# Clearing the score stacks with on-chip memsets, splitting the first group's stack loads in half, and rescheduling the LayerNorm statistics

A Trainium2 kernel in raw Bass, reviewed for correctness before it was run.

## The reference

~~~python
import numpy as np
import jax
import jax.numpy as jnp
def _softmax(x, axis=-1):
    return jax.nn.softmax(x, axis=axis)
def _gelu(x):
    return jax.nn.gelu(x, approximate=True)
def _silu(x):
    return jax.nn.silu(x)
def _sigmoid(x):
    return jax.nn.sigmoid(x)
def _layernorm(x, axis=-1, eps=1e-05):
    m = jnp.mean(x, axis=axis, keepdims=True)
    v = jnp.var(x, axis=axis, keepdims=True)
    return (x - m) / jnp.sqrt(v + eps)
def _scatter_add(tgt, idx, src, axis=0):
    return tgt.at[idx].add(src)
def _segment_sum(src, seg, n):
    return jax.ops.segment_sum(src, seg, n)
kernel_name = 'mk_xattn_ffn_d1_seqx_r8_4ef74f'
def setup_inputs(seed: int=0):
    np.random.seed(seed)
    _w = jnp.asarray
    def _rec_inputs():
        import jax
        import jax.numpy as jnp
        _rk = jax.random.key(seed)
        x = -0.0002928 + 1 * jax.random.normal(jax.random.fold_in(_rk, 1), (32, 128, 128), jnp.float32)
        _lenS = 128 - jax.random.randint(jax.random.fold_in(_rk, 7), (32,), 0, max(1, 128 // 4) + 1, jnp.int32)
        _lenS2 = 128 - jax.random.randint(jax.random.fold_in(_rk, 8), (32,), 0, max(1, 128 // 4) + 1, jnp.int32)
        _ctx_1024P = jax.random.normal(jax.random.fold_in(_rk, 11), (32, 16, 128), jnp.float32)
        _ctx_1024c = jax.random.dirichlet(jax.random.fold_in(_rk, 511), 0.3 * jnp.ones((16,), jnp.float32), (32, 128))
        _ctx_1024t = jnp.einsum('bsk,bkd->bsd', _ctx_1024c, _ctx_1024P)
        _ctx_1024t = _ctx_1024t * jax.lax.rsqrt(jnp.mean(jnp.square(_ctx_1024t)) + 1e-12) * 0.953939
        ctx_1024 = -1.39393e-06 + 0.999914 * (_ctx_1024t + 0.3 * jax.random.normal(jax.random.fold_in(_rk, 611), (32, 128, 128), jnp.float32))
        _validS = jnp.arange(128)[None, :] < _lenS[:, None]
        _validS2 = jnp.arange(128)[None, :] < _lenS2[:, None]
        _causal = jnp.tril(jnp.ones((128, 128), dtype=bool))
        mask_BxS2_bf1 = jnp.ones((32, 128), dtype=bool)
        return (x, ctx_1024, mask_BxS2_bf1)
    x, ctx_1024, mask_BxS2_bf1 = _rec_inputs()
    def _L0_xattn_setup():
        import jax, jax.numpy as jnp
        import numpy as np
        B, TQ, TKV, C, H = (2, 256, 256, 128, 16)
        HD = C // H
        key = jax.random.key(seed)
        k1, k2, k3, k4, k5 = jax.random.split(key, 5)
        scale = 0.02
        return {'x_q': jax.random.normal(k1, (B, TQ, C), jnp.float32), 'x_kv': jax.random.normal(k2, (B, TKV, C), jnp.float32), 'q_tok_mask': jnp.ones((B, TQ), dtype=bool), 'kv_tok_mask': jnp.ones((B, TKV), dtype=bool), 'Wq': jax.random.normal(k3, (C, C), jnp.float32) * scale, 'Wkv': jax.random.normal(k4, (2 * C, C), jnp.float32) * scale, 'Wc': jax.random.normal(k5, (C, C), jnp.float32) * scale}
    _L0_xattn_all = _L0_xattn_setup()
    _L0_xattn_in = {k: v for k, v in _L0_xattn_all.items() if k in ('Wq', 'Wkv', 'Wc')}
    del _L0_xattn_all
    def _L0_ffn_setup():
        import jax, jax.numpy as jnp
        import numpy as np
        D = 128
        F = 512
        E = 8
        K = 2
        B, S = (4, 256)
        key = jax.random.key(seed)
        ks = jax.random.split(key, 6)
        scale_in = 1.0 / np.sqrt(D)
        scale_mid = 1.0 / np.sqrt(F)
        return {'x': jax.random.normal(ks[0], (B, S, D), dtype=jnp.float32), 'router_w': jax.random.normal(ks[1], (E, D), dtype=jnp.float32) * scale_in, 'w1': jax.random.normal(ks[2], (E, F, D), dtype=jnp.float32) * scale_in, 'b1': jax.random.normal(ks[3], (E, F), dtype=jnp.float32) * 0.01, 'w2': jax.random.normal(ks[4], (E, D, F), dtype=jnp.float32) * scale_mid, 'b2': jax.random.normal(ks[5], (E, D), dtype=jnp.float32) * 0.01}
    _L0_ffn_all = _L0_ffn_setup()
    _L0_ffn_in = {k: v for k, v in _L0_ffn_all.items() if k in ('router_w', 'w1', 'b1', 'w2', 'b2')}
    del _L0_ffn_all
    return {'x': x, 'ctx_1024': ctx_1024, 'mask_BxS2_bf1': mask_BxS2_bf1, 'L0_xattn_Wq': _L0_xattn_in['Wq'], 'L0_xattn_Wkv': _L0_xattn_in['Wkv'], 'L0_xattn_Wc': _L0_xattn_in['Wc'], 'L0_ffn_router_w': _L0_ffn_in['router_w'], 'L0_ffn_w1': _L0_ffn_in['w1'], 'L0_ffn_b1': _L0_ffn_in['b1'], 'L0_ffn_w2': _L0_ffn_in['w2'], 'L0_ffn_b2': _L0_ffn_in['b2']}
def reference(x, ctx_1024, mask_BxS2_bf1, L0_xattn_Wq, L0_xattn_Wkv, L0_xattn_Wc, L0_ffn_router_w, L0_ffn_w1, L0_ffn_b1, L0_ffn_w2, L0_ffn_b2):
    import jax
    import jax.numpy as jnp
    def _L0_xattn_ref(x_q, x_kv, q_tok_mask, kv_tok_mask, Wq, Wkv, Wc):
        import jax, jax.numpy as jnp
        import numpy as np
        B, TQ, TKV, C, H = (2, 256, 256, 128, 16)
        HD = C // H
        b, tq, c = x_q.shape
        tkv = x_kv.shape[1]
        q = (x_q @ Wq.T).reshape(b, tq, H, HD).transpose(0, 2, 1, 3)
        kv = x_kv @ Wkv.T
        k, v = (kv[..., :c], kv[..., c:])
        k = k.reshape(b, tkv, H, HD).transpose(0, 2, 1, 3)
        v = v.reshape(b, tkv, H, HD).transpose(0, 2, 1, 3)
        scores = jnp.einsum('bhqd,bhkd->bhqk', q, k) / jnp.sqrt(jnp.float32(HD))
        mask = (q_tok_mask[:, :, None] & kv_tok_mask[:, None, :])[:, None]
        scores = jnp.where(mask, scores, jnp.float32(-1000000000.0))
        att = jax.nn.softmax(scores, axis=-1)
        y = jnp.einsum('bhqk,bhkd->bhqd', att, v)
        y = y.transpose(0, 2, 1, 3).reshape(b, tq, c)
        return y @ Wc.T
    def _L0_ffn_ref(x, router_w, w1, b1, w2, b2):
        import jax, jax.numpy as jnp
        import numpy as np
        D = 128
        F = 512
        E = 8
        K = 2
        B, S = (4, 256)
        orig_shape = x.shape
        xf = x.reshape(-1, D)
        logits = jnp.einsum('td,ed->te', xf, router_w)
        top_vals, top_idx = jax.lax.top_k(logits, K)
        probs = jax.nn.softmax(top_vals, axis=-1)
        out = jnp.zeros_like(xf)
        for e in range(E):
            w = jnp.sum(jnp.where(top_idx == e, probs, 0.0), axis=-1)
            h = jax.nn.gelu(jnp.einsum('td,fd->tf', xf, w1[e]) + b1[e], approximate=False)
            y = jnp.einsum('tf,df->td', h, w2[e]) + b2[e]
            out = out + w[:, None] * y
        return out.reshape(orig_shape)
    x = x + _L0_xattn_ref(_layernorm(x, axis=-1), ctx_1024, mask_BxS2_bf1, mask_BxS2_bf1, L0_xattn_Wq, L0_xattn_Wkv, L0_xattn_Wc)
    x = x + _L0_ffn_ref(_layernorm(x, axis=-1), L0_ffn_router_w, L0_ffn_w1, L0_ffn_b1, L0_ffn_w2, L0_ffn_b2)
    return x
_drawn_inputs = setup_inputs
def setup_inputs(seed=0):
    import zlib
    import numpy as np
    out = dict(_drawn_inputs(seed))
    spreads = {}
    factors = {'L0_xattn_Wq': 18.569, 'L0_ffn_b1': 8.0, 'L0_ffn_b2': 8.0}
    for name, (base, spread) in spreads.items():
        noise = np.random.default_rng([zlib.crc32(name.encode()), seed]).standard_normal(out[name].shape)
        drawn = base * np.exp(spread * noise) if base else spread * noise
        out[name] = jnp.asarray(drawn.astype(out[name].dtype))
    for name, factor in factors.items():
        out[name] = (out[name] * factor).astype(out[name].dtype)
    return out
~~~

## The kernel before

This version passed the check below.

Parts that the change does not touch are left out, as marked.

~~~python
import math
from contextlib import ExitStack
import concourse.bass as bass
from concourse import mybir
F32 = mybir.dt.float32
BF16 = mybir.dt.bfloat16
U8 = mybir.dt.uint8
I32 = mybir.dt.int32
U32 = mybir.dt.uint32
ALU = mybir.AluOpType
ACT = mybir.ActivationFunctionType
AX = mybir.AxisListType
P = 128
BATCH, SEQ, D = 32, 128, 128
HEADS = 16
HD = D // HEADS
PAIRS = HEADS // 2
GB = 4
GROUPS = BATCH // GB
GT = GB * SEQ
EPS = 1e-5
EXPERTS, FF = 8, 512
FC = FF // P
HALF = P // 2
SLOT = 2 * HD
SIDE_ROW = 6 * SLOT
SHIFT_ROW = SIDE_ROW + 3
ROWS = SIDE_ROW + 6
Q_PARTS = (0, 0, 1, 1, 0, 2)
K_PARTS = (0, 1, 0, 1, 2, 0)
SLOTS = 8
SIDE = 6
PART_DMAS = len(Q_PARTS)
UNITS = HEADS // 4
LAG = 3
LAST_SLOT = BATCH + LAG + 1
ROUND = BATCH // GB
RR = 3
ROUTE_AT = 2 * GB + 1
SENDS = {1: 1, 2: 2, 3: 3, 4: 2}
SENDS_LAST = {0: 3, 1: 3, 2: 2}
RING = 3
TOKENS = BATCH * SEQ
TOPK = 2
REGION = TOKENS + P
ROW = D + 2
TILES = TOKENS * TOPK // P + EXPERTS - 1
FIRST_ROUNDS = 6
FIRST_BATCHES = FIRST_ROUNDS * GB
FIRST = FIRST_BATCHES * SEQ * TOPK // P - EXPERTS
REST = TILES - FIRST
OLD_TILES = FIRST + EXPERTS + 7
FIRST_GROUPS = FIRST_BATCHES // GB
FOUND_AT = OLD_TILES + 3
TRING = 12
WRING = 6
AHEAD = 2
BULK = 8
PADS_AT = 24
LAST_SENDS_AT = 8
DROPPED = 2 * TOKENS + 1
VW = 16
WIDE = D + EXPERTS
XT_AT = GB + 1
PROJ = P
GAP_STEP = 13
PICKED_STEP = 12
RANKS_STEP = 14
ROUTE_STEPS = 20
PAD_CONSTS = 5
FIRST_STEPS = 20
PADS_STEP = FIRST_STEPS + 2
TABLE_STEPS = FIRST_STEPS + 30
def bf16_parts(value):
    import numpy as np
    rest, parts = np.float32(value), []
    for _ in range(3):
        bits = np.array(rest, np.float32).view(np.uint32)
        top = np.array((int(bits) & 0xFFFF0000), np.uint32).view(np.float32)
        parts.append(float(top))
        rest = np.float32(rest - top)
    return parts
def xattn_ffn(nc, x, ctx_t, mask, mask_t, wq_t, wkv_t, wc_t, router_t, w1_t, b1, w2_t, b2, out):
    stack = ExitStack()
    with stack:
        def sb(name, shape, dt=F32):
            return stack.enter_context(nc.sbuf_tensor(name, shape, dt))
        def ps(name, shape, dt=F32):
            return stack.enter_context(nc.psum_tensor(name, shape, dt))
        def sem(name):
            return stack.enter_context(nc.semaphore(name))
# ... lines 92 to 104 left out
        ident_wide = sb("ident_wide", [P, WIDE])
        wc_sb, ident = wc_wide[:, 0:D], ident_wide[:, 0:P]
        ident_b = sb("ident_b", [P, P], BF16)
        ctx_sb = [sb(f"ctx{i}", [P, GT]) for i in range(RING)]
        kmask = [sb(f"kmask{i}", [P, GT], BF16) for i in range(RING)]
        kmask8 = [sb(f"kmask8_{i}", [P, GT], U8) for i in range(2)]
        no_rows = sb("no_rows", [2 * SLOTS, GT])
        ctx_m = [sb(f"ctx_m{i}", [P, GT]) for i in range(2)]
        stats, stats2 = (sb(name, [P, BATCH, 6]) for name in ("stats", "stats2"))
        rstd, var_eps, qscale, mean_diff, moment_sum, diff_sq = (
            sb(name, [P, BATCH]) for name in ("rstd", "var_eps", "qscale", "mean_diff", "moment_sum", "diff_sq"))
        moments2 = sb("moments2", [P, BATCH, 2])
        rstd2, var_eps2, offset = (sb(name, [P, BATCH]) for name in ("rstd2", "var_eps2", "offset"))
# ... lines 118 to 122 left out
        qpart = [sb(f"qpart{i}", [P, GT], BF16) for i in range(3)]
        kpart = [sb(f"kpart{i}", [P, GT], BF16) for i in range(3)]
        krest, qrest = sb("krest", [P, GT]), sb("qrest", [P, GT])
        SW = PAIRS * GT // 2
# ... lines 127 to 204 left out
        prep = ps("prep", [P, GT])
        tail = ps("tail", [P, GT])
        heads = ps("heads", [P, GT])
        feed = ps("feed", [P, GT])
        shift_ps = prep[:].bitcast(BF16)[0:2 * 4 * PAIRS, 6 * SEQ:7 * SEQ]
        heads_ps = heads[:, 0:2 * SEQ].rearrange("p (h c) -> p h c", c=VW)
        first_total_ps, total_ps = feed[:, GT - EXPERTS:GT], tail[:, GT - EXPERTS:GT]
        rank_ps = [(tail if r == ROUND - 1 else feed)[:, 0:GB * EXPERTS] for r in range(ROUND)]
        proj_ps = prep[:, PROJ:PROJ + WIDE]
        up_ps = [smax[i][:].rearrange("p i q -> p (i q)") for i in range(2)]
        down_ps = [sexp[i][:].rearrange("p i q -> p (i q)")[:, 0:D] for i in range(2)]
        xg_ps = [prep[:, 0:P], heads[:, 0:P]]
        key_terms_d = nc.dram_tensor("key_terms_d", [GROUPS, 2, SLOTS, GT], BF16, kind="Internal").ap()
        query_terms_d = nc.dram_tensor("query_terms_d", [GROUPS, 2, SLOTS, GT], BF16, kind="Internal").ap()
        mask_d = nc.dram_tensor("mask_d", [GROUPS, GT], BF16, kind="Internal").ap()
        dispatch_d = nc.dram_tensor("dispatch_d", [EXPERTS * REGION + P, ROW], F32, kind="Internal").ap()
        result_d = nc.dram_tensor("result_d", [TOPK * TOKENS, D], F32, kind="Internal").ap()
        masks_loaded = sem("masks_loaded")
        mask_cols_loaded = sem("mask_cols_loaded")
        x_loaded = [sem(f"x_loaded{i}") for i in range(5)]
        kv_loaded = sem("kv_loaded")
        q_weights_loaded = sem("q_weights_loaded")
# ... lines 227 to 230 left out
        router_centred = sem("router_centred")
        router_set = sem("router_set")
        router_through = sem("router_through")
        wide_set = sem("wide_set")
        mask_prep = sem("mask_prep")
        mask_stored = sem("mask_stored")
        no_rows_set = sem("no_rows_set")
        zero_rows = [sem(f"zero_rows{i}") for i in range(2)]
        terms_stored = sem("terms_stored")
        ctx_loaded = [sem(f"ctx_loaded{i}") for i in range(RING)]
        terms_loaded = sem("terms_loaded")
        k_loaded = sem("k_loaded")
        q_loaded = sem("q_loaded")
        shift_loaded = [sem(f"shift_loaded{i}") for i in range(2)]
# ... lines 245 to 322 left out
        y_sent = [sem(f"y_sent{i}") for i in range(TRING)]
        found_loaded = [sem(f"found_loaded{i}") for i in range(GROUPS)]
        found_added = sem("found_added")
        out_stored = sem("out_stored")
        assert EXPERTS == GROUPS
        neg = bf16_parts(-1e9)
        LN_PARTS = ((0, GB), (GB, 2 * GB), (2 * GB, 3 * GB), (3 * GB, 4 * GB), (4 * GB, BATCH))
        MASK_STEPS = 8
        def ctx_ready(eng, g):
            eng.wait_ge(ctx_loaded[g % RING], 32 * (g // RING + 1))
        def stack_ready(eng, g):
            if g < 2:
                eng.wait_ge(zero_rows[g], 16)
            eng.wait_ge(terms_loaded, 32 * (g + 1))
            eng.wait_ge(k_loaded, 16 * PART_DMAS * (g + 1))
            eng.wait_ge(q_loaded, 16 * PART_DMAS * (g + 1))
        def routed(eng, r, n):
            eng.wait_ge(route_steps[r % RR], ROUTE_STEPS * (r // RR) + n)
        def batches(r):
            return slice(GB * r, GB * (r + 1))
        def rows_gone(eng, r):
            eng.wait_ge(rows_sent[r % RR], 16 * TOPK * GB * (r // RR + 1))
        def feeding(s, lag):
            g, off = divmod(s + lag, GB)
            return g if off == 0 and 2 <= g < GROUPS else None
        def turning(s):
            g, off = divmod(s - XT_AT, GB)
# ... lines 350 to 366 left out
        def _(sp):
            def load_x(part):
                at = slice(*LN_PARTS[part])
                sp.dma_start(xs[:, at, :], x[:, at, :]).then_inc(x_loaded[part], 16)
            def load_kmask(g):
                to, of = (kmask8[g], mask) if g < 2 else (kmask[g % RING], mask_d)
                sp.dma_start(to[:], of[g:g + 1, :].to_broadcast([P, GT])).then_inc(ctx_loaded[g % RING], 16)
            def load_ctx(g):
                sp.dma_start(ctx_sb[g % RING][:], ctx_t[:, g * GT:(g + 1) * GT]).then_inc(ctx_loaded[g % RING], 16)
                load_kmask(g)
            def load_terms(g):
                if g >= RING:
                    sp.wait_ge(sexp_done, UNITS * GB * (g - RING + 1))
                if g:
                    sp.wait_ge(terms_loaded, 32 * g)
                for tile, terms in ((kstack[g % RING], key_terms_d), (qstack[g % RING], query_terms_d)):
                    src = terms[g].rearrange("h s t -> (h s) t").rearrange("s (o t) -> s o t", o=1)
                    sp.dma_start(tile[SIDE::SLOTS], src.to_broadcast([2 * SLOTS, PAIRS, GT])).then_inc(terms_loaded, 16)
            def load_part(g, part, side):
                if side == "k":
                    sp.wait_ge(k_split, 4 * g + (1, 3, 4)[part])
                    tile, parts, src, landed = kstack[g % RING], K_PARTS, kpart[part], k_loaded
                else:
                    sp.wait_ge(q_split, 4 * g + (1, 3, 4)[part])
                    tile, parts, src, landed = qstack[g % RING], Q_PARTS, qpart[part], q_loaded
                for slot in range(len(parts)):
                    if parts[slot] == part:
                        sp.dma_start(tile[slot::SLOTS], src[:]).then_inc(landed, 16)
            def load_shift(n):
                sp.wait_ge(shift_copied, n + 1)
                rows = qstack[n // GB % RING][SIDE::2 * SLOTS]
                sp.dma_start(rows[:, :, n % GB * SEQ:(n % GB + 1) * SEQ], shift_t[n % 2][:]).then_inc(shift_loaded[n % 2], 16)
            load_x(0)
            load_kmask(0)
            sp.dma_start(mask_rows8[:], mask).then_inc(masks_loaded, 16)
            load_x(1)
            load_ctx(1)
            load_x(2)
            sp.wait_ge(mask_prep, MASK_STEPS)
            for h in range(2):
                sp.dma_start(key_terms_d[:, h], key_terms).then_inc(terms_stored, 16)
                sp.dma_start(query_terms_d[:, h], query_terms).then_inc(terms_stored, 16)
            for part in range(3):
                load_part(0, part, "k")
            sp.wait_ge(terms_stored, 64)
            load_terms(0)
            for part in range(3):
                load_part(0, part, "q")
            sp.dma_start(mask_d, mask_rows[:]).then_inc(mask_stored, 16)
            load_terms(1)
            sp.wait_ge(mask_stored, 16)
            load_ctx(2)
            for part in range(3):
                load_part(1, part, "k")
            zero_to = stacks[SLOTS - 1::SLOTS, 2 * SW:].rearrange("p (o c) -> p o c", c=GT)
            sp.dma_start(zero_to, no_rows[:].rearrange("p (o c) -> p o c", o=1).to_broadcast([2 * SLOTS, zero_to.shape[1], GT])).then_inc(
                zero_rows[1], 16)
            for part in range(3):
                load_part(1, part, "q")
            for s in range(BATCH + 1):
                g = feeding(s, 5)
                if g is not None:
                    load_terms(g)
                    load_part(g, 0, "k")
                g = feeding(s, 4)
                if g is not None:
                    load_part(g, 1, "k")
                    load_part(g, 2, "k")
                g = feeding(s, 3)
                if g is not None:
                    load_part(g, 0, "q")
                g = feeding(s, 2)
                if g is not None:
                    load_part(g, 1, "q")
                    load_part(g, 2, "q")
                if s:
                    load_shift(s - 1)
                if s in (1, 2):
                    load_x(s + 2)
                g = feeding(s, 10)
                if g is not None and g >= RING:
                    sp.wait_ge(v_done, g - RING + 1)
                    load_ctx(g)
                if s % GB == GB - 1:
                    sp.dma_start(w2_sb[:, s // GB:s // GB + 1], w2_t[:, s // GB:s // GB + 1]).then_inc(w2_loaded, 16)
                if s == 9:
                    sp.dma_start(b1_cols[:], b1.rearrange("o (c p) -> p (o c)", p=P), allow_slow_non_contiguous=True).then_inc(bias_loaded, 16)
                if s == 13:
                    sp.dma_start(b2_sb[:], b2.to_broadcast([P, EXPERTS * D])).then_inc(bias_loaded, 16)
                if s == 17:
                    sp.wait_ge(consts_made, PAD_CONSTS)
                    sp.dma_start(dispatch_d[EXPERTS * REGION:, :], pad_row[:]).then_inc(idle_rows_stored, 16)
            def load_tile(t, r, at):
                if t >= TRING:
                    sp.wait_ge(y_sent[r], ring_count(t - TRING, r))
                sp.dma_start(xg[r], dispatch_d[bass.ds(at, P), :]).then_inc(xg_loaded[r], 16)
            def load_w1(t, r, e):
                if t >= WRING:
                    sp.wait_ge(up_done, t - WRING + 1)
                sp.dma_start(w1_ring[r][:], w1_t.rearrange("p e f -> p (e f)")[:, bass.ds(e * FF, FF)]).then_inc(w1_loaded[r], 16)
            def store_pad(at):
                sp.dma_start(dispatch_d[bass.ds(at, P), :], pad_row[:]).then_inc(pads_sent, 16)
            sp.wait_ge(table_steps, FIRST_STEPS)
            experts = table_values(mybir.EngineType.SP, expert_of, 0, EXPERTS - 1)
# ... lines 471 to 508 left out
            for g in range(FIRST_GROUPS - 1, GROUPS):
                store_out(g)
            sp.wait_ge(out_stored, 16 * GROUPS)
        @block.gpsimd
        def _(pool):
# ... lines 514 to 517 left out
            for m, fill in ((ident, 1.0), (centre, 1.0 - 1.0 / D), (ident_b, 1.0)):
                nc.gpsimd.affine_select(out=m[:], in_=m[:], compare_op=ALU.not_equal, fill=fill, base=0,
                                        pattern=[[-1, P]], channel_multiplier=1).then_inc(ident_made, 1)
            nc.gpsimd.memset(minus_half[:], -0.5).then_inc(pow_set, 1)
            nc.gpsimd.memset(zero[:], 0.0).then_inc(pow_set, 1)
            nc.gpsimd.memset(euler[:], math.e).then_inc(pow_set, 1)
            nc.gpsimd.memset(query_terms, 0.0).then_inc(terms_cleared, 1)
            pool.wait_ge(pow_set, 3)
            def mask_ctx(g):
                ctx_ready(pool, g)
                pool.wait_ge(k_done, g - 1)
                pool.wait_ge(ctx_masked, g)
                nc.gpsimd.tensor_tensor(ctx_m[g % 2][:], ctx_sb[g % RING][:], kmask[g % RING][:], ALU.mult).then_inc(ctx_masked, 1)
            def query_scale(part):
                first, end = LN_PARTS[part]
                pool.wait_ge(ln_var, part + 1)
                nc.gpsimd.tensor_tensor(rstd[:, first:end], var_eps[:, first:end],
                                        minus_half[:].to_broadcast([P, end - first]), ALU.pow).then_inc(ln_rstd, 1)
                pool.wait_ge(ln_rstd, part + 1)
                pool.wait_ge(mask_prep, 1)
# ... lines 538 to 583 left out
            def row_scale(r):
                at = batches(r)
                pool.wait_ge(ln2_var, r + 1)
                nc.gpsimd.tensor_tensor(rstd2[:, at], var_eps2[:, at],
                                        minus_half[:].to_broadcast([P, GB]), ALU.pow).then_inc(ln2_rstd, 1)
                pool.wait_ge(ln2_rstd, r + 1)
                pool.wait_ge(ln2_minus, r + 1)
                nc.gpsimd.tensor_tensor(offset[:, at], moments2[:, at, 0], rstd2[:, at], ALU.mult).then_inc(offset_made, 1)
            def place_rows(r):
                if r >= RR:
# ... lines 594 to 604 left out
            def share_ratio(r):
                pool.wait_ge(gap_scaled, r + 1)
                nc.gpsimd.tensor_tensor(ratio[r % RR][:], euler[:].to_broadcast([P, GB]), scaled_gap[r % RR][:], ALU.pow).then_inc(ratio_done, 1)
            def send_ready(r):
                routed(pool, r, ROUTE_STEPS)
# ... lines 610 to 625 left out
                    send_ready(r)
                send_row(r, sent[r])
                sent[r] += 1
            for s in range(LAST_SLOT + 1):
                if 0 < s <= BATCH:
                    split_shift(s - 1)
                if s == 4:
                    prepare_values(1)
                if s == 6:
                    constants()
                if s in (5, 8):
                    query_scale(3 if s == 5 else 4)
                g = feeding(s, 7)
                if g is not None:
# ... lines 640 to 685 left out
            def store_tile(t, r, first=False):
# ... lines 687 to 690 left out
                nc.gpsimd.indirect_dma_start(
                    out=result_d, out_offset=bass.IndirectOffsetOnAxis(ap=xg[r][:, D + 1:D + 2].bitcast(U32), axis=0),
                    in_=y_out[r][:], in_offset=None, bounds_check=TOPK * TOKENS - 1,
                    oob_is_err=False).then_inc(y_sent[r], 16)
# ... lines 695 to 698 left out
        @block.scalar
        def _(act):
            act.dma_start(ctx_sb[0][:], ctx_t[:, 0:GT]).then_inc(ctx_loaded[0], 16)
            act.dma_start(mask_cols8[:], mask_t).then_inc(mask_cols_loaded, 16)
            act.dma_start(wkv_sb[:], wkv_t).then_inc(kv_loaded, 16)
            act.dma_start(wq_sb[:], wq_t).then_inc(q_weights_loaded, 16)
            act.wait_ge(no_rows_set, 1)
            zero_to = stacks[SLOTS - 1::SLOTS, 0:2 * SW].rearrange("p (o c) -> p o c", c=GT)
            act.dma_start(zero_to, no_rows[:].rearrange("p (o c) -> p o c", o=1).to_broadcast([2 * SLOTS, zero_to.shape[1], GT])).then_inc(
                zero_rows[0], 16)
            act.dma_start(wc_sb, wc_t).then_inc(out_weights_loaded, 16)
            act.dma_start(router_sb[:], router_t).then_inc(router_loaded, 16)
            def split_k(g, bank):
                act.wait_ge(k_done, g + 1)
                if g:
                    act.wait_ge(k_loaded, 16 * PART_DMAS * g)
                nc.scalar.activation(kpart[0][:], bank[:], ACT.Copy).then_inc(k_split, 1)
            def split_k_rest(g):
                act.wait_ge(k_split, 4 * g + 2)
                nc.scalar.activation(kpart[1][:], krest[:], ACT.Copy).then_inc(k_split, 1)
            def copy_xqt(g, bank):
                act.wait_ge(xqt_done, g + 1)
                if g:
                    act.wait_ge(q_done, g)
                nc.scalar.activation(xq_t[:], bank[:], ACT.Copy).then_inc(xqt_copied, 1)
            def split_q(g, bank):
                act.wait_ge(q_done, g + 1)
                if g:
                    act.wait_ge(q_loaded, 16 * PART_DMAS * g)
                nc.scalar.activation(qpart[0][:], bank[:], ACT.Copy).then_inc(q_split, 1)
            def split_q_rest(g):
                act.wait_ge(q_split, 4 * g + 2)
                nc.scalar.activation(qpart[1][:], qrest[:], ACT.Copy).then_inc(q_split, 1)
            def copy_v(g):
                act.wait_ge(v_done, g + 1)
                act.wait_ge(values_set, min(g, 1) + 1)
# ... lines 735 to 750 left out
            def copy_attn(n):
                act.wait_ge(attn_done, n + 1)
                if n:
                    act.wait_ge(heads_done, n)
                nc.scalar.activation(attn_t[:].rearrange("p c q -> p (c q)"), tail[:, 0:2 * SEQ], ACT.Copy).then_inc(attn_copied, 1)
            def exp(n, u):
                m, hp = u // 2, 1 - u % 2
# ... lines 758 to 791 left out
            split_q_rest(0)
            split_k(1, tail)
            copy_xqt(1, heads)
            split_k_rest(1)
            split_q(1, heads)
            split_q_rest(1)
            for s in range(LAST_SLOT + 1):
                e, a, p = s - LAG, s - LAG - 1, s - LAG - 2
                if e == 0:
                    act.wait_ge(terms_stored, 64)
                if 0 <= e < BATCH:
                    exp(e, 0)
                g = feeding(s, 6)
                if g is not None:
                    split_k(g, feed)
                g = feeding(s, 5)
# ... lines 808 to 885 left out
        def _(pe):
# ... lines 887 to 999 left out
            project_q(0, prep)
            project_k(1, tail)
            turn_xq(1, heads)
            project_q(1, heads)
            for s in range(LAST_SLOT + 1):
                m, e = s if s < BATCH else None, s - LAG if 0 <= s - LAG < BATCH else None
                a, p = s - LAG - 1, s - LAG - 2
                if m is not None and m % GB == 0:
                    stack_ready(pe, m // GB)
                if e is not None:
                    pe.wait_ge(shift_loaded[e % 2], 16 * (e // 2 + 1))
                scores(m, e, 0)
                if turning(s) is not None:
                    turn_x(turning(s), min(a, BATCH))
                g = feeding(s, 6)
                if g is not None:
# ... lines 1016 to 1018 left out
                if g is not None:
                    pe.wait_ge(k_split, 4 * g + 2)
                    turn_xq(g, feed)
                scores(m, e, 1)
                r = routing(s, 3)
                if r is not None:
                    if r == 0:
                        pe.wait_ge(ranks_set, 2)
                    pe.wait_ge(q_split, 4 * min(r + 4, GROUPS - 1) + 2)
                    if r == FIRST_ROUNDS:
                        pe.wait_ge(table_steps, 1)
                    elif r == FIRST_ROUNDS - 1:
                        pe.wait_ge(v_copied, GROUPS)
                    rank(r)
                if 0 <= a < BATCH:
                    if a == 0:
                        pe.wait_ge(k_split, 6)
                    attend(a)
                if 0 < s <= BATCH:
# ... lines 1038 to 1046 left out
                if s % GB == 1 and s // GB < GROUPS:
                    g = s // GB
                    pe.wait_ge(q_split, 4 * min(g + 1, GROUPS - 1) + 2)
                    if g == 0:
                        pe.wait_ge(k_split, 2)
                    if g >= 3:
                        routed(pe, g - 3, RANKS_STEP)
# ... lines 1054 to 1106 left out
            for t in range(TILES):
# ... lines 1108 to 1112 left out
                if t == FIRST:
                    pe.wait_ge(table_steps, TABLE_STEPS)
                if t and bulk_at(t):
                    experts = table_values(mybir.EngineType.PE, expert_of, t, EXPERTS - 1)
                between(t)
            down(TILES - 1, (TILES - 1) % 2, experts[in_bulk(TILES - 1)])
        @block.vector
        def _(dve):
            nc.vector.memset(no_rows[:], 0.0).then_inc(no_rows_set, 1)
            nc.vector.memset(key_terms[:, 0:5:2, :], 1.0).then_inc(terms_cleared, 1)
            nc.vector.memset(key_terms[:, 6:8, :], 0.0).then_inc(terms_cleared, 1)
            for i in range(2):
                nc.vector.memset(shift[i][:], 0.0).then_inc(shift_cleared, 1)
            def row_stats(first, end):
                for n in range(first, end):
                    nc.vector.bn_stats(stats[:, n, :], xs[:, n, :]).then_inc(ln_stats, 1)
            def row_moments(part):
                at = slice(*LN_PARTS[part])
                dve.wait_ge(ln_stats, at.stop)
                nc.vector.tensor_tensor(mean_diff[:, at], stats[:, at, 1], stats[:, at, 4], ALU.subtract).then_inc(ln_moments, 1)
                nc.vector.tensor_tensor(moment_sum[:, at], stats[:, at, 2], stats[:, at, 5], ALU.add).then_inc(ln_moments, 1)
                dve.wait_ge(ln_moments, 4 * part + 2)
                nc.vector.scalar_tensor_tensor(out=diff_sq[:, at], in0=mean_diff[:, at], scalar=0.25, in1=mean_diff[:, at],
                                               op0=ALU.mult, op1=ALU.mult).then_inc(ln_moments, 1)
                nc.vector.tensor_scalar(moment_sum[:, at], moment_sum[:, at], 1.0 / D, EPS,
                                        ALU.mult, ALU.add).then_inc(ln_moments, 1)
                dve.wait_ge(ln_moments, 4 * part + 4)
                nc.vector.tensor_tensor(var_eps[:, at], moment_sum[:, at], diff_sq[:, at], ALU.add).then_inc(ln_var, 1)
            def split_rest(g, bank, rest, parts, split):
                dve.wait_ge(split, 4 * g + 1)
                nc.vector.tensor_tensor(rest[:], bank[:], parts[0][:], ALU.subtract).then_inc(split, 1)
# ... lines 1144 to 1167 left out
            def row_var2(r):
                at = batches(r)
                dve.wait_ge(ln2_moments, at.stop)
                nc.vector.tensor_scalar(moments2[:, at, 0], moments2[:, at, 0], -1.0, None, ALU.mult).then_inc(ln2_minus, 1)
                nc.vector.tensor_scalar(var_eps2[:, at], moments2[:, at, 1], EPS, None, ALU.add).then_inc(ln2_var, 1)
            def ids():
                return iota8[:].rearrange("p (o e) -> p o e", o=1).to_broadcast([P, GB, EXPERTS])
            def wide(t, r):
                return t[r % RR][:].rearrange("p (b o) -> p b o", o=1).to_broadcast([P, GB, EXPERTS])
            def top_of(r, k):
# ... lines 1178 to 1180 left out
                else:
                    dve.wait_ge(resid_done, GB * (r + 1))
                nc.vector.tensor_reduce(top[k][i][:], src, AX.X, ALU.max).then_inc(route_steps[i], 1)
            def mark_equal(r, k):
                i, src = r % RR, (logits[:, batches(r), :], masked[r % RR][:])[k]
                routed(dve, r, (1, 7)[k])
                nc.vector.tensor_tensor(tmp8[i][:], src, wide(top[k], r), ALU.is_equal).then_inc(route_steps[i], 1)
            def mark_number(r, k):
                i = r % RR
# ... lines 1190 to 1192 left out
            def first_number(r, k):
                i = r % RR
                routed(dve, r, (3, 9)[k])
                nc.vector.tensor_reduce(index[i][:], tmp8[i][:], AX.X, ALU.min).then_inc(route_steps[i], 1)
            def choose(r, k):
                i = r % RR
# ... lines 1199 to 1243 left out
            def share_sum(r):
                i = r % RR
                dve.wait_ge(ratio_done, r + 1)
                nc.vector.tensor_scalar(index[i][:], ratio[i][:], 1.0, None, ALU.add).then_inc(route_steps[i], 1)
            def share_first(r):
                i = r % RR
                if r >= RR:
                    rows_gone(dve, r - RR)
                routed(dve, r, ROUTE_STEPS - 2)
                nc.vector.reciprocal(rows_out[i][:, :, 0, D], index[i][:]).then_inc(route_steps[i], 1)
            def share_second(r):
                i = r % RR
# ... lines 1256 to 1267 left out
            step(nc.vector.tensor_scalar(mask_cols[:], mask_cols8[:], float(HD) ** -0.5, None, ALU.mult))
            dve.wait_ge(x_loaded[0], 16)
            row_stats(0, GB)
            row_moments(0)
# ... lines 1272 to 1274 left out
            dve.wait_ge(mask_prep, 2)
            dve.wait_ge(terms_cleared, 3)
            for s in range(3):
                step(nc.vector.tensor_scalar(key_terms[:, 2 * s + 1, :], mask_rows[:], -neg[s], neg[s], ALU.mult, ALU.add))
                step(nc.vector.tensor_copy(query_terms[:, 2 * s + 1, :], mask_rows[:]))
            assert steps[0] == MASK_STEPS
            dve.wait_ge(x_loaded[1], 16)
            row_stats(GB, 2 * GB)
            row_moments(1)
            split_rest(0, feed, krest, kpart, k_split)
            mask_first_ctx(1)
            dve.wait_ge(x_loaded[2], 16)
            row_stats(2 * GB, 3 * GB)
            row_moments(2)
            split_rest(0, prep, qrest, qpart, q_split)
            split_rest(1, tail, krest, kpart, k_split)
            consts = [0]
            def const(ins):
                consts[0] += 1
                ins.then_inc(consts_made, 1)
                dve.wait_ge(consts_made, consts[0])
            table = [0]
# ... lines 1297 to 1300 left out
            def spread(t, n):
                return t.rearrange("p (e o) -> p e o", o=1).to_broadcast([1, t.shape[1], n])
            def by_tile(t, n):
                return t.rearrange("p (o e) -> p o e", o=1).to_broadcast([1, n, t.shape[1]])
# ... lines 1305 to 1332 left out
                    link(nc.vector.tensor_copy(expert_of[:, 0:FIRST], expert_f))
                    link(nc.vector.tensor_tensor(first(passed2), first(passed), by_tile(steps_at[:, 0:EXPERTS], FIRST), ALU.mult))
                    link(nc.vector.tensor_reduce(start_f, first(passed2), AX.X, ALU.add))
                    link(nc.vector.scalar_tensor_tensor(out=start_of[:, 0:FIRST], in0=tile_no, scalar=float(P), in1=start_f,
                                                        op0=ALU.mult, op1=ALU.add))
                    assert table[0] == FIRST_STEPS, table[0]
            for s in range(LAST_SLOT + 1):
                m, a, p = s, s - LAG - 1, s - LAG - 2
                if m < BATCH:
                    take_max(m, 0)
                if s == 0:
                    split_rest(1, heads, qrest, qpart, q_split)
                if s == 7:
                    dve.wait_ge(iotas_made, 5)
                    const(nc.vector.tensor_copy(first_row[:], first_row_i[:]))
                    const(nc.vector.tensor_copy(iota8[:], iota_i[:]))
                    const(nc.vector.memset(carry[:, 0, :], 0.0))
                    const(nc.vector.memset(pad_row[:], 0.0))
                    const(nc.vector.memset(pad_row[:, D + 1:D + 2].bitcast(I32), DROPPED))
                    assert consts[0] == PAD_CONSTS
                r = routing(s, 4)
                late = r is not None and r < FIRST_ROUNDS - 1
                if late:
                    row_indices(r)
# ... lines 1357 to 1363 left out
                if g is not None:
                    split_rest(g, feed, qrest, qpart, q_split)
                if 0 <= p - 1 < BATCH:
                    row_stats2(p - 1)
                r = routing(s, 0)
                if r is not None:
                    top_of(r, 0)
                r = routing(s, 2)
                if r is not None:
                    first_number(r, 1)
                if m < BATCH:
                    take_max(m, 1)
                if late:
                    share_sum(routing(s, 4))
                r = routing(s, 0)
                if r is not None:
                    mark_equal(r, 0)
                r = routing(s, 1)
                if r is not None:
# ... lines 1383 to 1387 left out
                if g is not None:
                    split_rest(g, feed, krest, kpart, k_split)
                if 0 <= p - 1 < BATCH:
                    row_moments2(p - 1)
                r = routing(s, 1)
                if r is not None:
                    top_of(r, 1)
                if m < BATCH:
                    take_max(m, 2)
                if late:
                    share_first(routing(s, 4))
                r = routing(s, 0)
                if r is not None:
                    mark_number(r, 0)
                    row_var2(r)
                r = routing(s, 1)
# ... lines 1404 to 1408 left out
                    top_gap(r)
                r = routing(s, 3)
                if r is not None:
                    row_ranks(r)
                if m < BATCH:
                    take_max(m, 3)
                if late:
                    share_second(routing(s, 4))
                r = routing(s, 0)
                if r is not None:
                    first_number(r, 0)
                r = routing(s, 2)
                if r is not None:
# ... lines 1422 to 1431 left out
                if r is not None:
                    row_numbers(r)
                if r is not None and r >= FIRST_ROUNDS - 1:
                    row_indices(r)
                    share_sum(r)
                    share_first(r)
                    share_second(r)
                if s == LAST_SLOT - 4:
                    dve.wait_ge(sexp_done, UNITS * FIRST_BATCHES)
                    const(nc.vector.tensor_copy(tile_lim, tile_lim_i[:]))
                    const(nc.vector.tensor_copy(tile_no, tile_no_i[:]))
                if LAST_SLOT - 3 <= s < LAST_SLOT:
                    table_first(s - LAST_SLOT + 3)
                if s == 4:
                    dve.wait_ge(x_loaded[3], 16)
                    row_stats(3 * GB, 4 * GB)
                    row_moments(3)
                if s in (5, 6, 7):
                    if s == 5:
                        dve.wait_ge(x_loaded[4], 16)
                    row_stats((16, 22, 27)[s - 5], (22, 27, 32)[s - 5])
                    if s == 7:
                        row_moments(4)
            def route_last(r):
                row_stats2(BATCH - 1)
                top_of(r, 0)
                row_moments2(BATCH - 1)
                mark_equal(r, 0)
                row_var2(r)
# ... lines 1461 to 1579 left out
def kernel(x, ctx_1024, mask_BxS2_bf1, L0_xattn_Wq, L0_xattn_Wkv, L0_xattn_Wc, L0_ffn_router_w, L0_ffn_w1, L0_ffn_b1,
# ... lines 1581 to 1607 left out
    args = [nc.dram_tensor(f"{name}_dram", a.shape, mb.dt.from_np(a.dtype), kind="ExternalInput").ap()
            for name, a in arrays.items()]
    out = nc.dram_tensor("out_dram", (SEQ, BATCH, D), mb.dt.float32, kind="ExternalOutput").ap()
# ... lines 1611 to 1614 left out
~~~

## The change

The unused rows of the key and query stacks are no longer zeroed by wide DMAs from a zero tile. GpSimd and VectorE clear the three ring slots with 32-bit memsets, counted on `cleared`. Group 0's stack parts are loaded in two column halves so that the scores of batches 0 and 1 can start early, and the mask terms are stored once in DRAM instead of twice. The later LayerNorm row statistics are spread between the `take_max` calls, so they fill gaps on VectorE instead of forming one block per slot.

~~~diff
--- before.py
+++ after.py
@@ -70,8 +70,9 @@
 PAD_CONSTS = 5
 FIRST_STEPS = 20
 PADS_STEP = FIRST_STEPS + 2
 TABLE_STEPS = FIRST_STEPS + 30
+BF16_ONE = 0x3F80
 def bf16_parts(value):
     import numpy as np
     rest, parts = np.float32(value), []
     for _ in range(3):
@@ -107,9 +108,8 @@
         ident_b = sb("ident_b", [P, P], BF16)
         ctx_sb = [sb(f"ctx{i}", [P, GT]) for i in range(RING)]
         kmask = [sb(f"kmask{i}", [P, GT], BF16) for i in range(RING)]
         kmask8 = [sb(f"kmask8_{i}", [P, GT], U8) for i in range(2)]
-        no_rows = sb("no_rows", [2 * SLOTS, GT])
         ctx_m = [sb(f"ctx_m{i}", [P, GT]) for i in range(2)]
         stats, stats2 = (sb(name, [P, BATCH, 6]) for name in ("stats", "stats2"))
         rstd, var_eps, qscale, mean_diff, moment_sum, diff_sq = (
             sb(name, [P, BATCH]) for name in ("rstd", "var_eps", "qscale", "mean_diff", "moment_sum", "diff_sq"))
@@ -213,10 +213,10 @@
         proj_ps = prep[:, PROJ:PROJ + WIDE]
         up_ps = [smax[i][:].rearrange("p i q -> p (i q)") for i in range(2)]
         down_ps = [sexp[i][:].rearrange("p i q -> p (i q)")[:, 0:D] for i in range(2)]
         xg_ps = [prep[:, 0:P], heads[:, 0:P]]
-        key_terms_d = nc.dram_tensor("key_terms_d", [GROUPS, 2, SLOTS, GT], BF16, kind="Internal").ap()
-        query_terms_d = nc.dram_tensor("query_terms_d", [GROUPS, 2, SLOTS, GT], BF16, kind="Internal").ap()
+        key_terms_d = nc.dram_tensor("key_terms_d", [GROUPS, SLOTS, GT], BF16, kind="Internal").ap()
+        query_terms_d = nc.dram_tensor("query_terms_d", [GROUPS, SLOTS, GT], BF16, kind="Internal").ap()
         mask_d = nc.dram_tensor("mask_d", [GROUPS, GT], BF16, kind="Internal").ap()
         dispatch_d = nc.dram_tensor("dispatch_d", [EXPERTS * REGION + P, ROW], F32, kind="Internal").ap()
         result_d = nc.dram_tensor("result_d", [TOPK * TOKENS, D], F32, kind="Internal").ap()
         masks_loaded = sem("masks_loaded")
@@ -233,10 +233,10 @@
         router_through = sem("router_through")
         wide_set = sem("wide_set")
         mask_prep = sem("mask_prep")
         mask_stored = sem("mask_stored")
-        no_rows_set = sem("no_rows_set")
-        zero_rows = [sem(f"zero_rows{i}") for i in range(2)]
+        half_loaded = [sem(f"half_loaded{i}") for i in range(2)]
+        cleared = sem("cleared")
         terms_stored = sem("terms_stored")
         ctx_loaded = [sem(f"ctx_loaded{i}") for i in range(RING)]
         terms_loaded = sem("terms_loaded")
         k_loaded = sem("k_loaded")
@@ -327,14 +327,13 @@
         assert EXPERTS == GROUPS
         neg = bf16_parts(-1e9)
         LN_PARTS = ((0, GB), (GB, 2 * GB), (2 * GB, 3 * GB), (3 * GB, 4 * GB), (4 * GB, BATCH))
         MASK_STEPS = 8
+        CLEARS = (1, 5, 9)
         def ctx_ready(eng, g):
             eng.wait_ge(ctx_loaded[g % RING], 32 * (g // RING + 1))
         def stack_ready(eng, g):
-            if g < 2:
-                eng.wait_ge(zero_rows[g], 16)
-            eng.wait_ge(terms_loaded, 32 * (g + 1))
+            eng.wait_ge(terms_loaded, 64 * (g + 1))
             eng.wait_ge(k_loaded, 16 * PART_DMAS * (g + 1))
             eng.wait_ge(q_loaded, 16 * PART_DMAS * (g + 1))
         def routed(eng, r, n):
             eng.wait_ge(route_steps[r % RR], ROUTE_STEPS * (r // RR) + n)
@@ -376,23 +375,29 @@
                 load_kmask(g)
             def load_terms(g):
                 if g >= RING:
                     sp.wait_ge(sexp_done, UNITS * GB * (g - RING + 1))
+                if 0 < g < RING:
+                    sp.wait_ge(cleared, CLEARS[g])
                 if g:
-                    sp.wait_ge(terms_loaded, 32 * g)
+                    sp.wait_ge(terms_loaded, 64 * g)
                 for tile, terms in ((kstack[g % RING], key_terms_d), (qstack[g % RING], query_terms_d)):
-                    src = terms[g].rearrange("h s t -> (h s) t").rearrange("s (o t) -> s o t", o=1)
-                    sp.dma_start(tile[SIDE::SLOTS], src.to_broadcast([2 * SLOTS, PAIRS, GT])).then_inc(terms_loaded, 16)
-            def load_part(g, part, side):
+                    src = terms[g].rearrange("s (o t) -> s o t", o=1).to_broadcast([SLOTS, PAIRS, GT])
+                    for h in range(2):
+                        sp.dma_start(tile[HALF * h + SIDE:HALF * (h + 1):SLOTS], src).then_inc(terms_loaded, 16)
+            def load_part(g, part, side, half=None):
                 if side == "k":
                     sp.wait_ge(k_split, 4 * g + (1, 3, 4)[part])
                     tile, parts, src, landed = kstack[g % RING], K_PARTS, kpart[part], k_loaded
                 else:
                     sp.wait_ge(q_split, 4 * g + (1, 3, 4)[part])
                     tile, parts, src, landed = qstack[g % RING], Q_PARTS, qpart[part], q_loaded
+                if half:
+                    landed = half_loaded["kq".index(side)]
+                at = slice(0, GT) if half is None else slice(half * GT // 2, (half + 1) * GT // 2)
                 for slot in range(len(parts)):
                     if parts[slot] == part:
-                        sp.dma_start(tile[slot::SLOTS], src[:]).then_inc(landed, 16)
+                        sp.dma_start(tile[slot::SLOTS][:, :, at], src[:, at]).then_inc(landed, 16)
             def load_shift(n):
                 sp.wait_ge(shift_copied, n + 1)
                 rows = qstack[n // GB % RING][SIDE::2 * SLOTS]
                 sp.dma_start(rows[:, :, n % GB * SEQ:(n % GB + 1) * SEQ], shift_t[n % 2][:]).then_inc(shift_loaded[n % 2], 16)
@@ -402,28 +407,31 @@
             load_x(1)
             load_ctx(1)
             load_x(2)
             sp.wait_ge(mask_prep, MASK_STEPS)
-            for h in range(2):
-                sp.dma_start(key_terms_d[:, h], key_terms).then_inc(terms_stored, 16)
-                sp.dma_start(query_terms_d[:, h], query_terms).then_inc(terms_stored, 16)
+            sp.dma_start(key_terms_d, key_terms).then_inc(terms_stored, 16)
+            sp.dma_start(query_terms_d, query_terms).then_inc(terms_stored, 16)
+            sp.wait_ge(cleared, 1)
             for part in range(3):
-                load_part(0, part, "k")
-            sp.wait_ge(terms_stored, 64)
+                load_part(0, part, "k", 0)
+            sp.wait_ge(terms_stored, 32)
             load_terms(0)
             for part in range(3):
-                load_part(0, part, "q")
+                load_part(0, part, "q", 0)
+            for part in range(3):
+                load_part(0, part, "k", 1)
+            for part in range(3):
+                load_part(0, part, "q", 1)
             sp.dma_start(mask_d, mask_rows[:]).then_inc(mask_stored, 16)
             load_terms(1)
             sp.wait_ge(mask_stored, 16)
             load_ctx(2)
             for part in range(3):
                 load_part(1, part, "k")
-            zero_to = stacks[SLOTS - 1::SLOTS, 2 * SW:].rearrange("p (o c) -> p o c", c=GT)
-            sp.dma_start(zero_to, no_rows[:].rearrange("p (o c) -> p o c", o=1).to_broadcast([2 * SLOTS, zero_to.shape[1], GT])).then_inc(
-                zero_rows[1], 16)
-            for part in range(3):
+            for part in range(2):
                 load_part(1, part, "q")
+            load_x(3)
+            load_part(1, 2, "q")
             for s in range(BATCH + 1):
                 g = feeding(s, 5)
                 if g is not None:
                     load_terms(g)
@@ -440,10 +448,10 @@
                     load_part(g, 1, "q")
                     load_part(g, 2, "q")
                 if s:
                     load_shift(s - 1)
-                if s in (1, 2):
-                    load_x(s + 2)
+                if s == 2:
+                    load_x(4)
                 g = feeding(s, 10)
                 if g is not None and g >= RING:
                     sp.wait_ge(v_done, g - RING + 1)
                     load_ctx(g)
@@ -520,10 +528,14 @@
                                         pattern=[[-1, P]], channel_multiplier=1).then_inc(ident_made, 1)
             nc.gpsimd.memset(minus_half[:], -0.5).then_inc(pow_set, 1)
             nc.gpsimd.memset(zero[:], 0.0).then_inc(pow_set, 1)
             nc.gpsimd.memset(euler[:], math.e).then_inc(pow_set, 1)
-            nc.gpsimd.memset(query_terms, 0.0).then_inc(terms_cleared, 1)
+            nc.gpsimd.memset(stacks[:, 0:2 * SW].bitcast(U32), 0).then_inc(cleared, 1)
             pool.wait_ge(pow_set, 3)
+            def clear_piece(n):
+                at = slice(4 * SW + n * SW // 2, 4 * SW + (n + 1) * SW // 2)
+                pool.wait_ge(cleared, CLEARS[1])
+                nc.gpsimd.memset(stacks[:, at].bitcast(U32), 0).then_inc(cleared, 1)
             def mask_ctx(g):
                 ctx_ready(pool, g)
                 pool.wait_ge(k_done, g - 1)
                 pool.wait_ge(ctx_masked, g)
@@ -628,8 +640,11 @@
                 sent[r] += 1
             for s in range(LAST_SLOT + 1):
                 if 0 < s <= BATCH:
                     split_shift(s - 1)
+                if s in (1, 2, 3):
+                    for n in ((0,), (1,), (2, 3))[s - 1]:
+                        clear_piece(n)
                 if s == 4:
                     prepare_values(1)
                 if s == 6:
                     constants()
@@ -701,18 +716,16 @@
             act.dma_start(ctx_sb[0][:], ctx_t[:, 0:GT]).then_inc(ctx_loaded[0], 16)
             act.dma_start(mask_cols8[:], mask_t).then_inc(mask_cols_loaded, 16)
             act.dma_start(wkv_sb[:], wkv_t).then_inc(kv_loaded, 16)
             act.dma_start(wq_sb[:], wq_t).then_inc(q_weights_loaded, 16)
-            act.wait_ge(no_rows_set, 1)
-            zero_to = stacks[SLOTS - 1::SLOTS, 0:2 * SW].rearrange("p (o c) -> p o c", c=GT)
-            act.dma_start(zero_to, no_rows[:].rearrange("p (o c) -> p o c", o=1).to_broadcast([2 * SLOTS, zero_to.shape[1], GT])).then_inc(
-                zero_rows[0], 16)
             act.dma_start(wc_sb, wc_t).then_inc(out_weights_loaded, 16)
             act.dma_start(router_sb[:], router_t).then_inc(router_loaded, 16)
             def split_k(g, bank):
                 act.wait_ge(k_done, g + 1)
                 if g:
                     act.wait_ge(k_loaded, 16 * PART_DMAS * g)
+                if g == 1:
+                    act.wait_ge(half_loaded[0], 16 * PART_DMAS)
                 nc.scalar.activation(kpart[0][:], bank[:], ACT.Copy).then_inc(k_split, 1)
             def split_k_rest(g):
                 act.wait_ge(k_split, 4 * g + 2)
                 nc.scalar.activation(kpart[1][:], krest[:], ACT.Copy).then_inc(k_split, 1)
@@ -724,8 +737,10 @@
             def split_q(g, bank):
                 act.wait_ge(q_done, g + 1)
                 if g:
                     act.wait_ge(q_loaded, 16 * PART_DMAS * g)
+                if g == 1:
+                    act.wait_ge(half_loaded[1], 16 * PART_DMAS)
                 nc.scalar.activation(qpart[0][:], bank[:], ACT.Copy).then_inc(q_split, 1)
             def split_q_rest(g):
                 act.wait_ge(q_split, 4 * g + 2)
                 nc.scalar.activation(qpart[1][:], qrest[:], ACT.Copy).then_inc(q_split, 1)
@@ -797,9 +812,9 @@
             split_q_rest(1)
             for s in range(LAST_SLOT + 1):
                 e, a, p = s - LAG, s - LAG - 1, s - LAG - 2
                 if e == 0:
-                    act.wait_ge(terms_stored, 64)
+                    act.wait_ge(terms_stored, 32)
                 if 0 <= e < BATCH:
                     exp(e, 0)
                 g = feeding(s, 6)
                 if g is not None:
@@ -1005,8 +1020,11 @@
                 m, e = s if s < BATCH else None, s - LAG if 0 <= s - LAG < BATCH else None
                 a, p = s - LAG - 1, s - LAG - 2
                 if m is not None and m % GB == 0:
                     stack_ready(pe, m // GB)
+                if m == 2:
+                    pe.wait_ge(half_loaded[0], 16 * PART_DMAS)
+                    pe.wait_ge(half_loaded[1], 16 * PART_DMAS)
                 if e is not None:
                     pe.wait_ge(shift_loaded[e % 2], 16 * (e // 2 + 1))
                 scores(m, e, 0)
                 if turning(s) is not None:
@@ -1117,11 +1135,12 @@
                 between(t)
             down(TILES - 1, (TILES - 1) % 2, experts[in_bulk(TILES - 1)])
         @block.vector
         def _(dve):
-            nc.vector.memset(no_rows[:], 0.0).then_inc(no_rows_set, 1)
-            nc.vector.memset(key_terms[:, 0:5:2, :], 1.0).then_inc(terms_cleared, 1)
-            nc.vector.memset(key_terms[:, 6:8, :], 0.0).then_inc(terms_cleared, 1)
+            ones_two = (BF16_ONE << 16) | BF16_ONE
+            nc.vector.memset(key_terms[:, 0:5:2, :].bitcast(U32), ones_two).then_inc(terms_cleared, 1)
+            nc.vector.memset(key_terms[:, 6:8, :].bitcast(U32), 0).then_inc(terms_cleared, 1)
+            nc.vector.memset(query_terms.bitcast(U32), 0).then_inc(terms_cleared, 1)
             for i in range(2):
                 nc.vector.memset(shift[i][:], 0.0).then_inc(shift_cleared, 1)
             def row_stats(first, end):
                 for n in range(first, end):
@@ -1286,9 +1305,15 @@
             dve.wait_ge(x_loaded[2], 16)
             row_stats(2 * GB, 3 * GB)
             row_moments(2)
             split_rest(0, prep, qrest, qpart, q_split)
-            split_rest(1, tail, krest, kpart, k_split)
+            for n in range(4):
+                at = slice(2 * SW + n * SW // 2, 2 * SW + (n + 1) * SW // 2)
+                if not n:
+                    dve.wait_ge(cleared, 1)
+                nc.vector.memset(stacks[:, at].bitcast(U32), 0).then_inc(cleared, 1)
+                if n == 1:
+                    split_rest(1, tail, krest, kpart, k_split)
             consts = [0]
             def const(ins):
                 consts[0] += 1
                 ins.then_inc(consts_made, 1)
@@ -1335,14 +1360,22 @@
                     link(nc.vector.tensor_reduce(start_f, first(passed2), AX.X, ALU.add))
                     link(nc.vector.scalar_tensor_tensor(out=start_of[:, 0:FIRST], in0=tile_no, scalar=float(P), in1=start_f,
                                                         op0=ALU.mult, op1=ALU.add))
                     assert table[0] == FIRST_STEPS, table[0]
+            def stat_row(s, u):
+                if 3 <= s <= 7:
+                    if u == 0 and s < 5:
+                        dve.wait_ge(x_loaded[s], 16)
+                    row_stats(GB * s + u, GB * s + u + 1)
             for s in range(LAST_SLOT + 1):
                 m, a, p = s, s - LAG - 1, s - LAG - 2
                 if m < BATCH:
                     take_max(m, 0)
                 if s == 0:
                     split_rest(1, heads, qrest, qpart, q_split)
+                if s == 8:
+                    row_moments(4)
+                stat_row(s, 0)
                 if s == 7:
                     dve.wait_ge(iotas_made, 5)
                     const(nc.vector.tensor_copy(first_row[:], first_row_i[:]))
                     const(nc.vector.tensor_copy(iota8[:], iota_i[:]))
@@ -1372,8 +1405,9 @@
                 if r is not None:
                     first_number(r, 1)
                 if m < BATCH:
                     take_max(m, 1)
+                stat_row(s, 1)
                 if late:
                     share_sum(routing(s, 4))
                 r = routing(s, 0)
                 if r is not None:
@@ -1393,8 +1427,9 @@
                 if r is not None:
                     top_of(r, 1)
                 if m < BATCH:
                     take_max(m, 2)
+                stat_row(s, 2)
                 if late:
                     share_first(routing(s, 4))
                 r = routing(s, 0)
                 if r is not None:
@@ -1411,8 +1446,11 @@
                 if r is not None:
                     row_ranks(r)
                 if m < BATCH:
                     take_max(m, 3)
+                stat_row(s, 3)
+                if s == 3:
+                    row_moments(3)
                 if late:
                     share_second(routing(s, 4))
                 r = routing(s, 0)
                 if r is not None:
@@ -1441,18 +1479,8 @@
                     const(nc.vector.tensor_copy(tile_lim, tile_lim_i[:]))
                     const(nc.vector.tensor_copy(tile_no, tile_no_i[:]))
                 if LAST_SLOT - 3 <= s < LAST_SLOT:
                     table_first(s - LAST_SLOT + 3)
-                if s == 4:
-                    dve.wait_ge(x_loaded[3], 16)
-                    row_stats(3 * GB, 4 * GB)
-                    row_moments(3)
-                if s in (5, 6, 7):
-                    if s == 5:
-                        dve.wait_ge(x_loaded[4], 16)
-                    row_stats((16, 22, 27)[s - 5], (22, 27, 32)[s - 5])
-                    if s == 7:
-                        row_moments(4)
             def route_last(r):
                 row_stats2(BATCH - 1)
                 top_of(r, 0)
                 row_moments2(BATCH - 1)
~~~

## The check

The check is the build for the chip, then a run in the instruction-level simulator with its race detector on. The run must end, and the outputs must be finite and agree with the reference within bounds. The ways it can end:

A. it passes
B. a data race: two accesses to the same memory (SBUF, PSUM or DRAM) that nothing orders, a PSUM bank conflict among them
C. a semaphore race: a wait that different increments can meet, or an increment or clear that is not ordered with a wait and can change what the wait sees
D. deadlock or hang: instructions wait on each other for ever, whether the build finds the cycle, the simulator stops, or the run times out
E. NaN or inf turns up in an output or on the way
F. wrong values: finite, but they differ from the reference by more than the check allows
G. a read of memory that was never written or still holds another tile's data, or an access out of bounds
H. the build refuses the kernel: no space, an operand or instruction that the hardware rules do not allow, or a check of the builder such as low-precision accumulation
I. the chip stops the program with an error

## The review, before the run

**Stack clears against stack DMAs.** `zero_to` used `stacks[..., 0:2 * SW]` for ring slot 0 and `2 * SW:` for the rest, against an F32 `no_rows`. So `stacks` is 4-byte, 6·SW wide, with 2·SW per slot.
- GpSimd clears 0..2SW.
- VectorE clears 2SW..4SW in four SW/2 pieces.
- GpSimd clears 4SW..6SW in four pieces.
- Nothing is missed or overlapped.

**`cleared` counts.**
- GpSimd's first memset makes it 1. VectorE waits for 1 before its four pieces, giving 5. `clear_piece` waits for `CLEARS[1]` = 5, and its four pieces give 9.
- No increment can stand in for another.
- SP waits for 1 before any `load_part(0, ...)`, for 5 in `load_terms(1)` and for 9 in `load_terms(2)`. Each group's `load_part` calls follow on SP.
- PE sees the cleared row 7 through `terms_loaded`. From group 3 on only slots 0 to 6 are rewritten, so slot 7 stays zero.

**Terms.**
- `terms_stored` now totals 2·16 = 32, and both waits say 32.
- `load_terms` issues four DMAs, so 64 per group; its own wait and `stack_ready` both use 64.
- Rows 6:64:8 and 70:128:8 are eight each, which matches `[SLOTS, PAIRS, GT]`.

**Halves.**
- Half 0 increments `k_loaded`/`q_loaded` by 96, which keeps the old per-group arithmetic. Half 1 puts 96 on each `half_loaded`.
- Batches 0 and 1 read columns 0:256 only, and PE waits for both halves at `m == 2`.
- Reuse of `kpart`/`qpart` is closed: `split_k(1)` and `split_q(1)` wait for both semaphores, and the later part writers follow through `k_split`/`q_split`.
- The destination `[16, 8, 256]` against source `[128, 256]` has the form `load_shift` already uses.

**Deadlock.**
- `load_terms(1)` needs VectorE's pieces 2 and 3, which follow `split_rest(1, tail, ...)`. That needs `split_k(1)`, hence `half_loaded[0]`. SP issues those DMAs before `load_terms(1)`, and they need only `q_split` 4, which comes before the memsets.
- `load_part(1, 1, "q")` needs `q_split` 7, hence VectorE slot 0 and `scores(0)`. PE has every semaphore for that by then.
- SP slot 3 waits for 9, hence GpSimd slot 3 after `split_shift(2)`. That call feeds `load_shift(2)` and does not need it.
- No cycle is visible.

**Statistics.**
- `stat_row` covers 12..15 at s=3 and 16..31 at s=4..7, in order.
- `row_moments(3)` waits for `ln_stats` 16 and has it. `row_moments(4)` at s=8 waits for 32 and has it.
- `x_loaded[3]` is issued before SP's loop and `x_loaded[4]` at SP s=2, against VectorE waits at s=3 and s=4.
- GpSimd's `query_scale(4)` at s=8 waits on VectorE just after `take_max(8, 0)`. PE's scores for batch 8 need nothing from GpSimd after `split_shift(7)`.

**Mask-term memsets.**
- All three `terms_cleared` increments are now VectorE's, and the wait for 3 stands.
- 0x3F803F80 is 127·128·65537. It needs 23 significant bits, so it survives even an fp32 immediate (the Trainium skill, "DVE: scalar operands, raw-bit mode, write accounting and state across instructions", says immediates are fp32). Both halves are bf16 1.0.
- The row stride of 512 bf16 and the slot step of 1024 are both even, so the 32-bit view is legal in principle.
- exp's buffer appears to share this memory and still waits for the full store.

**Space.** Three semaphores leave and three arrive, and 2 KiB of SBUF is freed.

**Least trust.** `key_terms[:, 0:5:2, :].bitcast(U32)` is a widening bitcast of a stepped three-dimensional view whose definition is not shown. Next is any unseen early user of memory carved from `stacks`. The table tensors that appear to be carved there are written only after `sexp_done`, and the old zero-row DMAs already wrote these columns early.

Chances: A 86%, B 4%, C 1%, D 3%, E 1%, F 1%, G 1%, H 3%, I 0%.

Forecast: A

## The result

The version passed the check. It also gave the right result on a Trainium2 chip.

## Why

**Whole-slot clears against the loads.** The old zero DMAs wrote only row 7 of each eight, so they could overlap the part loads. The new memsets cover every row of a ring slot, so they must come before every load into it.

SP waits on `sp.wait_ge(cleared, 1)` before the first `load_part(0, part, "k", 0)`. It waits on `sp.wait_ge(cleared, CLEARS[g])`, that is 5 and 9, in `load_terms(1)` and `load_terms(2)`. Every other load of the group comes later in SP's code. PE no longer names the clears: it waits for loads that SP issued after them, which also orders its reads of the zeroed row. Without SP's wait for 1, nothing printed would keep group 0's key loads behind GpSimd's memset.

**One semaphore, two engines.** GpSimd brings `cleared` to 1. VectorE waits for 1 and adds four. GpSimd waits for `CLEARS[1]` in each `clear_piece` and adds four more. The phases cannot overlap, so each threshold has one meaning. Without VectorE's `if not n` wait, nothing printed would stop a VectorE piece from meeting SP's wait for 1 while slot 0 was still being cleared.

**Changed counts.** Terms are stored by two DMAs, so 32, and both SP and ACT wait for 32. An ACT wait left at 64 could never have been met. Terms are loaded by four DMAs per group, so 64. The wait inside `load_terms` and the one in `stack_ready` both moved to that number. A `stack_ready` left at 32 per group would have let group 1's terms wait pass on group 0's four DMAs alone.

**Halved loads.** The first half posts six DMAs, 96, on `k_loaded` or `q_loaded`, so later groups keep their arithmetic. The second half posts 96 on its own `half_loaded`. Batches 0 and 1 use columns 0 to 255, and PE waits for both second halves at `if m == 2:`.

The source tiles are reused by group 1. `split_k` and `split_q` therefore wait for `half_loaded` at `if g == 1:`. Without those lines ACT could overwrite `kpart[0]` or `qpart[0]` while a second-half DMA still read it.

**No cycle at start-up.** In ACT's code `split_q_rest(0)` stands before `split_k(1, tail)`. In SP's code the second-half key loads stand before `load_terms(1)`. In VectorE's code `split_rest(1, tail, ...)` stands before pieces 2 and 3.

VectorE's split waits for ACT's, which waits for SP's second-half key loads. SP reaches them before it waits for 5. Had SP issued them after `load_terms(1)`, SP would have waited for VectorE, VectorE for ACT, and ACT for SP.

**Statistics.** `stat_row` covers rows 12 to 15 at slot 3 and 16 to 31 at slots 4 to 7. `row_moments(3)` follows the sixteenth statistic and `row_moments(4)` the thirty-second. `load_x(3)` moved ahead of SP's slot loop and `load_x(4)` sits at slot 2, in time for waits at slots 3 and 4.

**The constant.** 0x3F803F80 puts bf16 1.0 in both halves of each word. It has 23 significant bits, so it is exact even if carried as fp32.

The run does not say which of these waits were needed: no version with one removed was run. Another wait may already cover the one at `m == 2`. The pass shows that the whole ordering sufficed for this check, not that each line is necessary.

## On a chip

A simulator pass alone leaves open how the chip carries the memset word 0x3F803F80: the Trainium skill's page on VectorE scalar operands says that an instruction immediate is fp32, and by the arithmetic above the word is exact in that form. The chip run gave the right result, which supports the word arriving intact but shows neither the encoding nor the margin of any wait.

## The review in hindsight

The forecast was right. What decided it was the count of `cleared` by phase (1, then 5, then 9), joined to the check that every load into a slot follows SP's wait for that phase. The reuse of `kpart` and `qpart` was closed by the right lines, the `if g == 1:` waits.

One step claimed more than it proved. The review says that the second-half loads "need only `q_split` 4, which comes before the memsets". The second increment of `q_split`, posted by VectorE, does stand before the memsets, and ACT's `split_q_rest(0)` stands before `split_k(1, tail)`. The poster of the fourth increment was not named, so its place relative to the memsets was assumed. The argument needs something else: that the fourth increment does not depend on ACT's `split_k(1, tail)` or on anything that waits for it, VectorE's pieces 2 and 3 included.

The place given least trust, the 32-bit view of `key_terms[:, 0:5:2, :]`, built and ran.

## What to carry to other kernels

When a clear grows from spare rows to a whole buffer, check what orders every load into that buffer after the clear. When the number of DMAs behind an event changes, recount every threshold on that semaphore, in every engine. When a load is split in two, check the reader of the second half and also the next writer of the source tile. When two engines count on one semaphore, check that each phase waits for the full count of the one before it.
